# A change to a kernel

A Trainium2 kernel in raw Bass. Each change is traced through the code before it is run; then its result is given, and at the end why.

## The inputs

From the reference program:

~~~python
kernel_name = 'mk_conv_seq_d1_conv_nchw256_r2_2ba782'
_drawn_inputs = setup_inputs
def setup_inputs(seed: int=0):
    np.random.seed(seed)
    _w = jnp.asarray
    def _rec_inputs():
        import jax
        import jax.numpy as jnp
        _gk = jax.random.key(seed)
        x = -0.0002928 + 1 * jax.random.normal(jax.random.fold_in(_gk, 1), (4, 128, 32, 32), jnp.float32)
        return x
    x = _rec_inputs()
    def _L0_conv_setup():
        import jax, jax.numpy as jnp
        import numpy as np
        GN_GROUPS = 8
        GN_EPS = 1e-05
        def _group_norm(x, w, b):
            B, C, H, W = x.shape
            g = x.reshape(B, GN_GROUPS, C // GN_GROUPS, H * W)
            mean = g.mean(axis=(2, 3), keepdims=True)
            var = g.var(axis=(2, 3), keepdims=True)
            g = (g - mean) * jax.lax.rsqrt(var + GN_EPS)
            h = g.reshape(B, C, H * W)
            return h * w[None, :, None] + b[None, :, None]
        key = jax.random.key(seed)
        ks = jax.random.split(key, 11)
        B, C, H, W = (4, 128, 32, 32)
        s = 1.0 / np.sqrt(C)
        inp = {'x': jax.random.normal(ks[0], (B, C, H, W), dtype=jnp.float32), 'gn_w': jnp.ones((C,), jnp.float32), 'gn_b': jnp.zeros((C,), jnp.float32), 'qw': jax.random.normal(ks[1], (C, C), jnp.float32) * s, 'qb': jnp.zeros((C,), jnp.float32), 'kw': jax.random.normal(ks[2], (C, C), jnp.float32) * s, 'kb': jnp.zeros((C,), jnp.float32), 'vw': jax.random.normal(ks[3], (C, C), jnp.float32) * s, 'vb': jnp.zeros((C,), jnp.float32), 'pw': jax.random.normal(ks[4], (C, C), jnp.float32) * s, 'pb': jnp.zeros((C,), jnp.float32)}
        return inp
    _L0_conv_all = _L0_conv_setup()
    _L0_conv_in = {k: v for k, v in _L0_conv_all.items() if k in ('gn_w', 'gn_b', 'qw', 'qb', 'kw', 'kb', 'vw', 'vb', 'pw', 'pb')}
    del _L0_conv_all
    return {'x': x, 'L0_conv_gn_w': _L0_conv_in['gn_w'], 'L0_conv_gn_b': _L0_conv_in['gn_b'], 'L0_conv_qw': _L0_conv_in['qw'], 'L0_conv_qb': _L0_conv_in['qb'], 'L0_conv_kw': _L0_conv_in['kw'], 'L0_conv_kb': _L0_conv_in['kb'], 'L0_conv_vw': _L0_conv_in['vw'], 'L0_conv_vb': _L0_conv_in['vb'], 'L0_conv_pw': _L0_conv_in['pw'], 'L0_conv_pb': _L0_conv_in['pb']}
def setup_inputs(seed=0):
    import zlib
    import numpy as np
    out = dict(_drawn_inputs(seed))
    spreads = {'L0_conv_gn_w': (1.0, 0.2),
     'L0_conv_gn_b': (0.0, 0.1),
     'L0_conv_qb': (0.0, 0.734),
     'L0_conv_kb': (0.0, 0.8),
     'L0_conv_vb': (0.0, 0.1),
     'L0_conv_pb': (0.0, 0.1)}
    factors = {}
    for name, (base, spread) in spreads.items():
        noise = np.random.default_rng([zlib.crc32(name.encode()), seed]).standard_normal(out[name].shape)
        drawn = base * np.exp(spread * noise) if base else spread * noise
        out[name] = jnp.asarray(drawn.astype(out[name].dtype))
    for name, factor in factors.items():
        out[name] = (out[name] * factor).astype(out[name].dtype)
    return out
~~~

## The kernel

This version passes the check below. Parts that the changes do not touch are left out, as marked.

~~~python
from contextlib import ExitStack
import concourse.bass as bass
from concourse import mybir
from concourse.alu_op_type import AluOpType as ALU
F32 = mybir.dt.float32
F32R = mybir.dt.float32r
ACT = mybir.ActivationFunctionType
P = 128
Q = 32
NQ = P // Q
GROUPS = 8
# ... lines 12 to 19 stand in the diff
    KT = N // P
    CQ = GC * Q
    HALVES = N // BANK
    PT = KT // 2
    VP = len(VSPLIT)
    VFIRST = [sum(VSPLIT[:k]) for k in range(VP)]
    SCALE = float(C) ** -0.5
# ... lines 27 to 36 stand in the diff
    assert B == 4 and C == P and HALVES == 2 and CH == 8 and KT == CH and sum(VSPLIT) == KT
    with ExitStack() as ctx:
        def sb(name, shape, dt=F32):
            return ctx.enter_context(nc.sbuf_tensor(name, shape, dt))
        def psum(name, shape):
# ... lines 42 to 47 stand in the diff
        GNW, GNB, QB, KB, VB, PB = range(6)
        ident = sb("ident", [P, P])
        group_mean = sb("group_mean", [P, P])
        deviation = sb("deviation", [P, P])
        minus_half = sb("minus_half", [P, 1])
        warm = sb("warm", [P, 1])
        wa_hi = sb("wa_hi", [P, P], F32R)
        wa_lo = sb("wa_lo", [P, P], F32R)
        wpv = sb("wpv", [P, P + 3])
        g_bias = wpv[:, P + 1:P + 2]
        row_const = wpv[:, P + 2:P + 3]
        out_bias = sb("out_bias", [P, 1])
        bn = sb("bn", [P, HALVES, 6])
        chan = sb("chan", [P, 2])
        neg_mean = sb("neg_mean", [P, 1])
        cvar = sb("cvar", [P, 1])
        gvar = sb("gvar", [P, 1])
        rstd = sb("rstd", [P, 1])
        gscale = sb("gscale", [P, 1])
        gshift = sb("gshift", [P, 1])
        h = sb("h", [P, N])
        h_hi = sb("h_hi", [P, 2, N], F32R)
        h_lo = sb("h_lo", [P, 2, N], F32R)
        g_hi = sb("g_hi", [P, N], F32R)
        g_lo = sb("g_lo", [P, N], F32R)
        v = sb("v", [P, 3, KT, P])
# ... lines 74 to 94 stand in the diff
        bn_ready, chan_ready, dmean_psum, neg_mean_ready = map(sem, ("bn_ready", "chan_ready", "dmean_psum", "neg_mean_ready"))
        cvar_ready, gvar_psum, gvar_ready, rstd_ready = map(sem, ("cvar_ready", "gvar_psum", "gvar_ready", "rstd_ready"))
        gscale_ready, gshift_ready = map(sem, ("gscale_ready", "gshift_ready"))
        h0_ready = [sem(f"h0_ready{f}") for f in range(HALVES)]
        h_ready, h_hi_ready, h0_lo_ready, h_lo_ready = map(sem, ("h_ready", "h_hi_ready", "h0_lo_ready", "h_lo_ready"))
# ... lines 100 to 181 stand in the diff
                if b == 0:
                    pe.wait_ge(h0_lo_ready, f + 1)
                else:
                    pe.wait_ge(h_lo_ready, b)
                pe.matmul(to, wa_hi[:, :], h_lo[:, b % 2, cs], start=False, stop=True).then_inc(g_psum, 1)
            def value_tiles(b, k):
                if b == 0 and k == 0:
# ... lines 189 to 196 stand in the diff
                        pe.wait_ge(h0_ready[1], 1)
                    pe.wait_ge(v_ready, VP * b + k)
                    pe.wait_ge(row_ready, VP * b + k)
                for u in range(VSPLIT[k]):
                    t = VFIRST[k] + u
                    last = pe.matmul(A1[:, PW1 * u:PW1 * (u + 1)], h[:, P * t:P * (t + 1)], wpv[:, 0:PW1], start=True, stop=True)
                last.then_inc(v_psum, 1)
            def scores(c):
                b, i = c // CH, c % CH
                if c == 0:
# ... lines 207 to 209 left out
                    pe.wait_ge(h_hi_ready, HALVES)
                    pe.wait_ge(h0_lo_ready, HALVES)
                elif i == 0 or c == 1 or i == GC:
                    half = 2 if i == GC else 1
                    pe.wait_ge(g_hi_ready, HALVES * b + half)
                    pe.wait_ge(g_lo_ready, HALVES * b + half)
                if c > 1:
                    pe.wait_ge(rowmin_ready, c - 1)
                qs = slice(P * i, P * (i + 1))
                for f in range(HALVES):
                    ks = slice(BANK * f, BANK * (f + 1))
                    pe.matmul(S[:, c % 2, ks], g_hi[:, qs], h_hi[:, b % 2, ks], start=True, stop=False)
                    pe.matmul(S[:, c % 2, ks], g_hi[:, qs], h_lo[:, b % 2, ks], start=False, stop=False)
                for f in range(HALVES):
# ... lines 224 to 277 stand in the diff
                b, i = c // CH, c % CH
                scores(c)
                if i == 0:
                    value_tiles(b, 1)
                    if b < L:
                        group_deviations(b + 1)
                if i == 1:
                    project_g(b, 1)
                    if b < L:
# ... lines 287 to 306 stand in the diff
                act.wait_ge(gshift_ready, b + 1)
                if b > 1:
                    act.wait_ge(scores_psum, CH * (b - 1))
                cs = slice(BANK * f0, BANK * f1)
                act.activation(h_hi[:, b % 2, cs], x_sb[:, b, cs], ACT.Identity, bias=gshift[:, :], scale=gscale[:, :])\
                   .then_inc(h_hi_ready, f1 - f0)
            def normalize(b):
                act.wait_ge(v_psum, VP * b)
                act.activation(h[:, :], x_sb[:, b, :], ACT.Identity, bias=gshift[:, :], scale=gscale[:, :]).then_inc(h_ready, 1)
            def round_g(b, f):
                act.wait_ge(g_psum, HALVES * b + f + 1)
                if b > 0:
                    act.wait_ge(scores_psum, CH * (b - 1) + GC * (f + 1))
                if b == 0 and f == 0:
# ... lines 321 to 328 stand in the diff
                act.activation(g_hi[:, 0:P], ACC[:, 0, 0:P], ACT.Identity, bias=g_bias).then_inc(g0_hi_first, 1)
            def copy_v(b, k):
                act.wait_ge(v_psum, VP * b + k + 1)
                if b > 2:
                    act.wait_ge(part_done, CH * (b - 2))
                n = VSPLIT[k]
# ... lines 335 to 359 stand in the diff
            for c in range(STEPS):
                b, i = c // CH, c % CH
                if i == 0:
                    copy_v(b, 1)
                if i == 1:
                    round_g(b, 1)
                if i == 2:
                    copy_v(b, 2)
                if i == 3 and b < L:
# ... lines 369 to 382 stand in the diff
                if b == 0:
                    dve.wait_ge(x0_loaded[f], 16)
                else:
                    dve.wait_ge(x1_loaded if b == 1 else xs_loaded, 16)
                    dve.wait_ge(chan_ready, b)
                dve.bn_stats(bn[:, f, :], x_sb[:, b, BANK * f:BANK * (f + 1)]).then_inc(bn_ready, 1)
            def channel_stats(b):
                dve.wait_ge(bn_ready, HALVES * (b + 1))
                if b > 0:
                    dve.wait_ge(dmean_psum, b)
                    dve.wait_ge(cvar_ready, b)
                    dve.wait_ge(neg_mean_ready, b)
                dve.bn_aggr(chan[:, :], bn[:, :, :].rearrange("p a b -> p (a b)")).then_inc(chan_ready, 1)
            def channel_vars(b):
# ... lines 397 to 400 left out
                dve.scalar_tensor_tensor(cvar[:, :], A0[:, 0:1], A0[:, 0:1], chan[:, 1:2], ALU.mult, ALU.add).then_inc(cvar_ready, 1)
                dve.tensor_tensor(neg_mean[:, :], A0[:, 0:1], chan[:, 0:1], ALU.subtract).then_inc(neg_mean_ready, 1)
            def group_var(b):
# ... lines 404 to 406 left out
                dve.tensor_scalar(gvar[:, :], A0[:, 2:3], EPS, None, ALU.add).then_inc(gvar_ready, 1)
            def shift(b):
                dve.wait_ge(gscale_ready, b + 1)
                dve.wait_ge(neg_mean_ready, b + 1)
                if b > 1:
                    dve.wait_ge(h_ready, b - 1)
                    dve.wait_ge(h_hi_ready, HALVES * b)
                if b == 1:
                    dve.wait_ge(h0_ready[1], 1)
                    dve.wait_ge(h_hi_ready, HALVES)
                dve.scalar_tensor_tensor(gshift[:, :], neg_mean[:, :], gscale[:, :], cols[:, GNB:GNB + 1], ALU.mult, ALU.add)\
                   .then_inc(gshift_ready, 1)
            def split_h0(f):
                dve.wait_ge(h0_ready[f], 1)
                dve.wait_ge(h_hi_ready, f + 1)
                cs = slice(BANK * f, BANK * (f + 1))
                dve.tensor_tensor(h_lo[:, 0, cs], h[:, cs], h_hi[:, 0, cs].bitcast(F32), ALU.subtract).then_inc(h0_lo_ready, 1)
            def split_g(b, f):
                dve.wait_ge(g_hi_ready, HALVES * b + f + 1)
                cs = slice(BANK * f, BANK * (f + 1))
                if b == 0 and f == 0:
# ... lines 428 to 435 stand in the diff
                dve.scalar_tensor_tensor(g_lo[:, 0:P], ACC[:, 0, 0:P], g_bias, g_hi[:, 0:P].bitcast(F32), ALU.add, ALU.subtract)\
                   .then_inc(g0_lo_first, 1)
            def row_terms(b, k):
                n, t0 = VSPLIT[k], VFIRST[k]
                tiles = A1[:, 0:PW1 * n].rearrange("p (t c) -> p t c", t=n)
                dve.wait_ge(v_ready, VP * b + k + 1)
                if b > 1:
                    dve.wait_ge(rowmin_ready, CH * (b - 1))
                dve.tensor_scalar(row_term[:, b % 2, t0:t0 + n], tiles[:, :, P], row_const, None, ALU.add).then_inc(row_ready, 1)
            def drain_scores(c):
                b, i = c // CH, c % CH
                dve.wait_ge(scores_psum, c + 1)
# ... lines 448 to 483 stand in the diff
            channel_stats(0)
            channel_vars(0)
            group_var(0)
            half_stats(1, 0)
            dve.wait_ge(wa_hi_ready, 1)
            dve.scalar_tensor_tensor(wa_lo[:, :], product_a, -SCALE, wa_hi[:, :].bitcast(F32), ALU.mult, ALU.subtract)\
               .then_inc(wa_lo_ready, 1)
            dve.wait_ge(cols_loaded, 16)
            shift(0)
            cs0 = slice(0, BANK)
            dve.wait_ge(gshift_ready, 1)
            dve.tensor_scalar(h[:, cs0], x_sb[:, 0, cs0], gscale[:, :], gshift[:, :], ALU.mult, ALU.add).then_inc(h0_ready[0], 1)
            split_h0(0)
# ... lines 497 to 506 stand in the diff
                    channel_vars(b + 1)
                if i == 2 and b < L:
# ... lines 509 to 521 stand in the diff
                    split_g(b, 1)
                if i == 2:
                    row_terms(b, 2)
                if i == 6 and b < L:
                    split_g(b + 1, 0)
                if i == 7 and b < L:
                    row_terms(b + 1, 0)
                if i == 7 and b < L - 1:
# ... lines 530 to 542 stand in the diff
                pool.wait_ge(gvar_ready, b + 1)
                if b == 1:
                    pool.wait_ge(h0_ready[0], 1)
                    pool.wait_ge(h_hi_ready, HALVES)
                if b > 1:
                    pool.wait_ge(h_ready, b - 1)
                    pool.wait_ge(h_hi_ready, HALVES * b)
                pool.tensor_tensor(rstd[:, :], gvar[:, :], minus_half[:, :], ALU.pow).then_inc(rstd_ready, 1)
                pool.wait_ge(rstd_ready, b + 1)
                pool.tensor_tensor(gscale[:, :], rstd[:, :], cols[:, GNW:GNW + 1], ALU.mult).then_inc(gscale_ready, 1)
            def split_h(b):
                pool.wait_ge(h_ready, b)
                pool.wait_ge(h_hi_ready, HALVES * (b + 1))
# ... lines 556 to 565 stand in the diff
                               pattern=[[-1, P]], channel_multiplier=1).then_inc(ident_ready, 1)
            gm = group_mean[:, :].rearrange("p (g c) -> p g c", g=GROUPS)
            pool.memset(group_mean[:, :], 1.0 / CPG).then_inc(gm_ready, 1)
            pool.wait_ge(gm_ready, 1)
            pool.affine_select(out=gm, in_=gm, compare_op=ALU.is_ge, fill=0.0, base=0,
# ... lines 571 to 576 left out
            pool.tensor_tensor(deviation[:, :], ident[:, :], group_mean[:, :], ALU.subtract).then_inc(dev_ready, 1)
            pool.wait_ge(half_ready, 1)
            pool.wait_ge(cols_loaded, 16)
            group_scale(0)
            pool.wait_ge(gshift_ready, 1)
            pool.tensor_scalar(h[:, BANK:N], x_sb[:, 0, BANK:N], gscale[:, :], gshift[:, :], ALU.mult, ALU.add)\
                .then_inc(h0_ready[1], 1)
            for c in range(STEPS):
# ... lines 585 to 595 stand in the diff
    import concourse.bacc as bacc
    from concourse.bass_utils import run_bass_kernel_spmd
    B, C, H, W = x.shape
    given = {
        "x": np.asarray(x).reshape(B, C, H * W),
        "vectors": np.stack([L0_conv_gn_w, L0_conv_gn_b, L0_conv_qb, L0_conv_kb, L0_conv_vb, L0_conv_pb], axis=1),
        "weights": np.stack([L0_conv_qw, L0_conv_kw, np.transpose(L0_conv_pw), L0_conv_vw]),
# ... lines 603 to 605 left out
    ins = {n: nc.dram_tensor(n, a.shape, mybir.dt.from_np(a.dtype), kind="ExternalInput").ap()
           for n, a in arrays.items()}
    out = nc.dram_tensor("out", arrays["x"].shape, F32, kind="ExternalOutput").ap()
    build(nc, **ins, out=out)
    got = run_bass_kernel_spmd(nc, [arrays], core_ids=[0])
    return got.results[0]["out"].reshape(B, C, H, W)
~~~

## The check

Each version is built for the chip and then run in the instruction-level simulator with its race detector on. The run must end, and the outputs must be finite and agree with the reference within bounds. A version can fail by a data race, a semaphore race, a deadlock, NaN or inf, wrong values, a read of memory that it has not written, or a refusal by the build. The simulator fills memory that was never written with NaN and refuses most reads of bytes that still belong to an earlier tile.

## Change 1, to the kernel above

~~~diff
--- before.py
+++ after.py
@@ -12,8 +12,10 @@
 EPS = 1e-5
 BANK = 512
 GC = 4
+VSPLIT = (3, 3, 2)
+SETS = (2, 2, 4, 4, 4, 4, 4, 4, 2, 2)
+FIRST_UNIT_STEPS = (3, 5, 7, 9)
 LAG = 7
-VSPLIT = (3, 3, 2)
 def build(nc, x, vectors, weights, out):
     B, C, N = x.shape
     CH = N // P
@@ -27,10 +29,11 @@
     CPG = C // GROUPS
     STEPS = B * CH
     L = B - 1
-    NG = STEPS // GC
-    MOVED_GROUPS = NG - 1
-    DIRECT = GC * MOVED_GROUPS
-    UNITS = GC * MOVED_GROUPS
+    NS = len(SETS)
+    LS = NS - 1
+    FIRST = [sum(SETS[:k]) for k in range(NS)]
+    DIRECT = FIRST[LS]
+    SPREAD_BY_DMA = NS - 2
     UW = 2 * CQ
     PN = 2 * P
     PW1 = P + 1
@@ -42,6 +45,22 @@
             return ctx.enter_context(nc.psum_tensor(name, shape, F32))
         def sem(name):
             return ctx.enter_context(nc.semaphore(name))
+        def set_of(c):
+            n = max(k for k in range(NS) if FIRST[k] <= c)
+            return n, c - FIRST[n]
+        def is_direct(c):
+            return c < SETS[0] or c >= DIRECT
+        def direct_number(c):
+            return c if c < SETS[0] else c - DIRECT + SETS[0]
+        def columns(n):
+            b, i = FIRST[n] // CH, FIRST[n] % CH
+            return b, slice(P * i, P * (i + SETS[n]))
+        def divided_in(c):
+            for n in range(1, NS):
+                last = FIRST[n] - 1
+                if c == (FIRST_UNIT_STEPS[last] + (2 if n == 1 else 1) if last < GC else last + LAG + 1):
+                    return n - 1
+            return None
         w_in = sb("w_in", [P, 4, P])
         QW, KW, PW, VW = range(4)
         cols = sb("cols", [P, 6])
@@ -74,21 +93,25 @@
         row_term = sb("row_term", [P, 2, CH])
         s_sb = sb("s_sb", [P, 3, N])
         rowmin = sb("rowmin", [P, CH])
-        den = sb("den", [P, CH])
-        rden = sb("rden", [P, CH])
-        pT = sb("pT", [P, 2, NQ, KT, CQ])
-        blocks = [sb("blocks0", [P, NQ, KT, GC, Q]), sb("blocks1", [P, NQ, KT, GC, Q])]
+        den = sb("den", [P, 2, GC])
+        rden = sb("rden", [P, 2, GC])
+        rden_rows = sb("rden_rows", [GC, 2, P])
+        rden_bc = sb("rden_bc", [P, 2, BANK])
+        xb = sb("xb", [P, B, N])
+        pT = sb("pT", [P, 2, GC * N])
+        blocks = sb("blocks", [P, 2, GC * N])
         x_sb = sb("x_sb", [P, B, N])
-        pair_T = sb("pair_T", [P, 2, KT, 2, P])
+        pair_T = sb("pair_T", [P, KT, 2, P])
+        row_store = nc.dram_tensor("row_store", [SPREAD_BY_DMA, BANK], F32, kind="Internal").ap()
         S = psum("S", [P, 2, N])
         ACC = psum("ACC", [P, 2, BANK])
         A0 = psum("A0", [P, BANK])
         A1 = psum("A1", [P, BANK])
-        pair_out = [ACC[:, 1, 0:PN], S[:, 1, 0:PN]]
+        sums = [A0[:, 0:PN]] + [ACC[:, n % 2, 0:P * SETS[n]] for n in range(1, LS)] + [S[:, 1, 0:PN]]
         PROD_V, PROD_ROW, PROD_G, PROD_C, PROD_B = 0, P, P + 1, P + 2, P + 3
         product_a = S[:, 0, 0:P]
         x0_loaded = [sem(f"x0_loaded{f}") for f in range(HALVES)]
-        x1_loaded, xs_loaded, w_loaded, cols_loaded = map(sem, ("x1_loaded", "xs_loaded", "w_loaded", "cols_loaded"))
+        x1_loaded, xs_loaded, w_loaded, w_vp_loaded, cols_loaded = map(sem, ("x1_loaded", "xs_loaded", "w_loaded", "w_vp_loaded", "cols_loaded"))
         ident_ready, gm_ready, dev_ready, half_ready = map(sem, ("ident_ready", "gm_ready", "dev_ready", "half_ready"))
         prod_psum, wa_hi_ready, wa_lo_ready = map(sem, ("prod_psum", "wa_hi_ready", "wa_lo_ready"))
         wpv_ready, bias_ready = map(sem, ("wpv_ready", "bias_ready"))
@@ -100,82 +123,109 @@
         g0_hi_first, g0_lo_first = map(sem, ("g0_hi_first", "g0_lo_first"))
         g_psum, g_hi_ready, g_lo_ready = map(sem, ("g_psum", "g_hi_ready", "g_lo_ready"))
         v_psum, v_ready, row_ready = map(sem, ("v_psum", "v_ready", "row_ready"))
+        xb_ready = sem("xb_ready")
         scores_psum, rowmin_ready, probs_ready, blocks_ready = map(sem, ("scores_psum", "rowmin_ready", "probs_ready", "blocks_ready"))
         moved = [[sem(f"moved{k}_{a}") for a in range(NQ)] for k in range(2)]
         MOVED = 16 * NQ
         part_done = sem("part_done")
-        rden_ready, normed_ready = map(sem, ("rden_ready", "normed_ready"))
-        out_ready, stored = map(sem, ("out_ready", "stored"))
-        tp_psum, pair_done = map(sem, ("tp_psum", "pair_done"))
+        rden_ready, rows_psum, rows_ready, rows_stored = map(sem, ("rden_ready", "rows_psum", "rows_ready", "rows_stored"))
+        rows_spread = [sem(f"rows_spread{k}") for k in range(2)]
+        bc_psum, bc_ready = map(sem, ("bc_psum", "bc_ready"))
+        normed_ready, out_ready, tail_out_ready, stored = map(sem, ("normed_ready", "out_ready", "tail_out_ready", "stored"))
+        tp_psum = sem("tp_psum")
         pair_ready = [sem(f"pair_ready{f}") for f in range(HALVES)]
-        pair_out_ready = sem("pair_out_ready")
+        def moved_view(n):
+            return pT[:, n % 2, 0:SETS[n] * N].rearrange("p (a t n) -> p a t n", a=NQ, t=KT)
+        def blocks_view(n):
+            return blocks[:, n % 2, 0:SETS[n] * N].rearrange("p (j t c q) -> p j t c q", j=NQ, t=KT, c=SETS[n])
         block = ctx.enter_context(nc.Block())
         @block.sync
         def _(sp):
-            def move_group(g):
-                sp.wait_ge(blocks_ready, GC * (g + 1))
-                if g > 1:
-                    sp.wait_ge(part_done, GC * (g - 1))
+            def move_set(n):
+                sp.wait_ge(blocks_ready, FIRST[n + 1] - SETS[0])
+                if n > 2:
+                    sp.wait_ge(part_done, FIRST[n - 1])
                 for a in range(NQ):
                     for j in range(NQ):
-                        sp.dma_start(pT[Q * j:Q * (j + 1), g % 2, a].rearrange("p t n -> p (t n)"),
-                                     blocks[g % 2][Q * a:Q * (a + 1), j].rearrange("p t c q -> p (t c q)"))\
-                          .then_inc(moved[g % 2][a], 16)
-            def store_group(g):
-                sp.wait_ge(out_ready, g + 1)
-                b, f = g // 2, g % 2
-                sp.dma_start(out[b, :, BANK * f:BANK * (f + 1)], x_sb[:, b, BANK * f:BANK * (f + 1)]).then_inc(stored, 16)
+                        sp.dma_start(moved_view(n)[Q * j:Q * (j + 1), a].rearrange("p t n -> p (t n)"),
+                                     blocks_view(n)[Q * a:Q * (a + 1), j].rearrange("p t c q -> p (t c q)"))\
+                          .then_inc(moved[n % 2][a], 16)
+            def spread_rows(n):
+                sp.wait_ge(rows_ready, n + 1)
+                sp.dma_start(row_store[n, 0:P * SETS[n]].rearrange("(c q) -> c q", q=P), rden_rows[0:SETS[n], n % 2, :])\
+                  .then_inc(rows_stored, 16)
+                sp.wait_ge(rows_stored, 16 * (n + 1))
+                if n > 1:
+                    sp.wait_ge(out_ready, n - 1)
+                sp.dma_start(rden_bc[:, n % 2, 0:P * SETS[n]], row_store[n:n + 1, 0:P * SETS[n]].to_broadcast([P, P * SETS[n]]))\
+                  .then_inc(rows_spread[n % 2], 16)
+            def store_set(n):
+                if n < SPREAD_BY_DMA:
+                    sp.wait_ge(out_ready, n + 1)
+                else:
+                    sp.wait_ge(tail_out_ready, n - SPREAD_BY_DMA + 1)
+                b, cs = columns(n)
+                sp.dma_start(out[b, :, cs], xb[:, b, cs]).then_inc(stored, 16)
             for f in range(HALVES):
                 cs = slice(BANK * f, BANK * (f + 1))
                 sp.dma_start(x_sb[:, 0, cs], x[0, :, cs]).then_inc(x0_loaded[f], 16)
+            sp.wait_ge(x0_loaded[0], 16)
             sp.dma_start(x_sb[:, 1, :], x[1]).then_inc(x1_loaded, 16)
             sp.dma_start(x_sb[:, 2:B, :], x[2:B].rearrange("b c n -> c b n")).then_inc(xs_loaded, 16)
-            for g in range(MOVED_GROUPS):
-                move_group(g)
-                if g > 2:
-                    store_group(g - 3)
-            for g in range(MOVED_GROUPS - 3, MOVED_GROUPS - 1):
-                store_group(g)
-            for r in range(2):
-                sp.wait_ge(pair_out_ready, r + 1)
-                cs = slice(BANK + PN * r, BANK + PN * (r + 1))
-                sp.dma_start(out[L, :, cs], x_sb[:, L, cs]).then_inc(stored, 16)
-                if r == 0:
-                    store_group(MOVED_GROUPS - 1)
-            sp.wait_ge(stored, 16 * (MOVED_GROUPS + 2))
+            spread_rows(0)
+            move_set(1)
+            spread_rows(1)
+            store_set(0)
+            for n in range(2, LS - 1):
+                move_set(n)
+                if n > 2:
+                    store_set(n - 2)
+                spread_rows(n)
+            move_set(LS - 1)
+            for n in range(LS - 3, NS):
+                store_set(n)
+            sp.wait_ge(stored, 16 * NS)
         @block.tensor
         def _(pe):
             def group_deviations(b):
                 pe.wait_ge(chan_ready, b + 1)
                 if b > 0:
                     pe.wait_ge(gvar_ready, b)
+                if b == 2:
+                    pe.wait_ge(normed_ready, 1)
                 pe.matmul(A0[:, 0:1], deviation[:, :], chan[:, 0:1], start=True, stop=True).then_inc(dmean_psum, 1)
             def group_vars(b):
                 pe.wait_ge(cvar_ready, b + 1)
                 pe.wait_ge(neg_mean_ready, b + 1)
                 pe.matmul(A0[:, 2:3], group_mean[:, :], cvar[:, :], start=True, stop=True).then_inc(gvar_psum, 1)
-            def query_key_products():
+            def query_key_product():
                 pe.wait_ge(w_loaded, 16)
+                pe.matmul(product_a, w_in[:, QW, :], w_in[:, KW, :], start=True, stop=True).then_inc(prod_psum, 1)
+            def value_products():
                 pe.wait_ge(cols_loaded, 16)
-                pe.matmul(product_a, w_in[:, QW, :], w_in[:, KW, :], start=True, stop=True).then_inc(prod_psum, 1)
+                pe.wait_ge(w_vp_loaded, 16)
                 pe.matmul(A1[:, PROD_G:PROD_G + 1], w_in[:, KW, :], cols[:, QB:QB + 1], start=True, stop=True)
+                keep_warm(1)
                 pe.matmul(A1[:, PROD_ROW:PROD_ROW + 1], w_in[:, QW, :], cols[:, KB:KB + 1], start=True, stop=True)
+                keep_warm(1)
                 pe.matmul(A1[:, PROD_C:PROD_C + 1], cols[:, QB:QB + 1].to_broadcast([P, P]), cols[:, KB:KB + 1], start=True, stop=True)
-            def value_products():
-                pe.matmul(A1[:, PROD_V:PROD_V + P], w_in[:, VW, :], w_in[:, PW, :], start=True, stop=True)
-                pe.matmul(A1[:, PROD_B:PROD_B + 1], w_in[:, PW, :], cols[:, VB:VB + 1], start=True, stop=True).then_inc(prod_psum, 1)
+                keep_warm(1)
+                pe.matmul(A1[:, PROD_B:PROD_B + 1], w_in[:, PW, :], cols[:, VB:VB + 1], start=True, stop=True)
+                pe.matmul(A1[:, PROD_V:PROD_V + P], w_in[:, VW, :], w_in[:, PW, :], start=True, stop=True).then_inc(prod_psum, 1)
             def keep_warm(n):
                 for _ in range(n):
                     pe.matmul(S[:, 0, BANK:BANK + P], ident[:, :], ident[:, :], start=True, stop=True)
             def project_g(b, f):
-                to = ACC[:, f, :] if b == 0 else A1[:, :]
+                to = ACC[:, 0, :] if b == 0 and f == 0 else A1[:, :]
                 cs = slice(BANK * f, BANK * (f + 1))
-                if b == 0:
+                if b == 0 and f == 0:
                     pe.wait_ge(wa_hi_ready, 1)
                     pe.wait_ge(wa_lo_ready, 1)
                 else:
                     pe.wait_ge(v_ready, VP * b if f == 0 else VP * b + 2)
                     pe.wait_ge(row_ready, VP * b if f == 0 else VP * b + 2)
+                    if f == 0:
+                        pe.wait_ge(rows_ready, 2 * b)
                 pe.wait_ge(h_hi_ready, HALVES * b + f + 1)
                 pe.matmul(to, wa_hi[:, :], h_hi[:, b % 2, cs], start=True, stop=False)
                 pe.matmul(to, wa_lo[:, :], h_hi[:, b % 2, cs], start=False, stop=False)
@@ -189,8 +239,9 @@
                     pe.wait_ge(wpv_ready, 2)
                     pe.wait_ge(bias_ready, 1)
                     pe.wait_ge(h0_ready[0], 1)
-                elif k == 0 or k == 2 and b > 0:
-                    pe.wait_ge(h_ready, b)
+                elif k == 0 or k == 2:
+                    if b > 0:
+                        pe.wait_ge(h_ready, b)
                     pe.wait_ge(g_lo_ready, HALVES * b + 1 + k // 2)
                 else:
                     if b == 0 and k == 1:
@@ -224,54 +275,82 @@
                     ks = slice(BANK * f, BANK * (f + 1))
                     last = pe.matmul(S[:, c % 2, ks], g_lo[:, qs], h_hi[:, b % 2, ks], start=False, stop=True)
                 last.then_inc(scores_psum, 1)
-            def value_part(m):
-                g, u = m // GC, m % GC
-                b, pair, half = g // 2, u // 2, u % 2
+            def turn_rden(n):
+                b = FIRST[n + 1] // CH if n > 1 else 0
+                pe.wait_ge(rden_ready, n + 1)
+                pe.wait_ge(v_ready, VP * (b + 1))
+                pe.wait_ge(row_ready, VP * (b + 1))
+                if n > 0:
+                    pe.wait_ge(rows_ready, n)
+                pe.transpose(A1[0:SETS[n], 0:P], rden[:, n % 2, 0:SETS[n]], ident[:, :]).then_inc(rows_psum, 1)
+            def broadcast_rden(n):
+                pe.wait_ge(rden_ready, n + 1)
+                pe.wait_ge(rowmin_ready, STEPS - 1)
+                for c in range(SETS[n]):
+                    last = pe.transpose(S[:, 0, BANK * (n % 2) + P * c:BANK * (n % 2) + P * (c + 1)],
+                                        rden[:, n % 2, c:c + 1].to_broadcast([P, P]), ident[:, :])
+                last.then_inc(bc_psum, 1)
+            def direct_unit(n, half):
+                if half == 0:
+                    for f in range(HALVES):
+                        pe.wait_ge(pair_ready[f], 2 if n == 0 else 4)
+                    pe.wait_ge(v_ready, VP if n == 0 else VP * B)
+                    if n == 0:
+                        pe.wait_ge(gvar_ready, 2)
+                for t in range(PT * half, PT * (half + 1)):
+                    last = pe.matmul(sums[n], v[:, FIRST[n] // CH % 3, t, :], pair_T[:, t].rearrange("p d q -> p (d q)"),
+                                     start=(t == 0), stop=(t == KT - 1))
+                last.then_inc(part_done, 1)
+            def moved_unit(n, u):
+                b, size = FIRST[n] // CH, SETS[n]
+                a0, width, half = (2 * (u // 2), 2, u % 2) if size == GC else (0, NQ, u)
                 if u == 0:
                     pe.wait_ge(v_ready, VP * (b + 1))
-                    if g > 1:
-                        pe.wait_ge(out_ready, g - 1)
-                    if g == 0:
+                    if n > 2:
+                        pe.wait_ge(normed_ready, n - 1)
+                    else:
+                        for f in range(HALVES):
+                            pe.wait_ge(pair_ready[f], 2)
+                if half == 0:
+                    for a in range(a0, a0 + width):
+                        pe.wait_ge(moved[n % 2][a], MOVED * ((n + 1) // 2))
+                to = sums[n].rearrange("p (a n) -> p a n", a=NQ)[:, a0:a0 + width]
+                for t in range(PT * half, PT * (half + 1)):
+                    last = pe.matmul(to, v[:, b % 3, t, :], moved_view(n)[:, a0:a0 + width, t, :], start=(t == 0), stop=(t == KT - 1))
+                last.then_inc(part_done, 1)
+            def value_unit(m):
+                n, u = set_of(m)
+                if n in (0, LS):
+                    direct_unit(n, u)
+                else:
+                    moved_unit(n, u)
+            def transpose_probs(c):
+                k = direct_number(c)
+                pe.wait_ge(probs_ready, c + 1)
+                for f in range(HALVES):
+                    to = (ACC[:, f, :] if c < SETS[0] else (A1, A0)[f])
+                    if c == 0:
                         pe.wait_ge(g_lo_ready, HALVES)
-                if half == 0:
-                    for a in (2 * pair, 2 * pair + 1):
-                        pe.wait_ge(moved[g % 2][a], MOVED * (g // 2 + 1))
-                to = ACC[:, g % 2, :].rearrange("p (c a q) -> p a c q", c=GC, a=NQ)[:, 2 * pair:2 * pair + 2]
-                for w in range(PT):
-                    t = PT * half + w
-                    last = pe.matmul(to, v[:, b % 3, t, :], pT[:, g % 2, 2 * pair:2 * pair + 2, t, :].rearrange("p a (c q) -> p a c q", c=GC), start=(t == 0), stop=(t == KT - 1))
-                last.then_inc(part_done, 1)
-            def transpose_probs(c):
-                pe.wait_ge(normed_ready, c + 1)
-                for f in range(HALVES):
-                    to = (A1, A0)[f]
-                    if c == DIRECT and f == 0:
-                        pe.wait_ge(v_ready, VP * B)
-                        pe.wait_ge(row_ready, VP * B)
-                    if c == DIRECT and f == 1:
+                    if c == DIRECT:
+                        pe.wait_ge(rows_ready, SPREAD_BY_DMA)
                         pe.wait_ge(gvar_ready, B)
-                    if c > DIRECT:
-                        pe.wait_ge(pair_ready[f], c - DIRECT)
+                        pe.wait_ge(part_done, SETS[0])
+                    if k > 0:
+                        pe.wait_ge(pair_ready[f], k)
                     for w in range(PT):
                         t = PT * f + w
                         last = pe.transpose(to[:, P * w:P * (w + 1)], s_sb[:, c % 3, P * t:P * (t + 1)], ident[:, :])
                     last.then_inc(tp_psum, 1)
-            def value_pair(r):
-                for f in range(HALVES):
-                    pe.wait_ge(pair_ready[f], 2 * (r + 1))
-                pe.wait_ge(out_ready, MOVED_GROUPS - 1)
-                to = pair_out[r]
-                for t in range(KT):
-                    last = pe.matmul(to, v[:, L % 3, t, :], pair_T[:, r, t].rearrange("p d q -> p (d q)"), start=(t == 0), stop=(t == KT - 1))
-                last.then_inc(pair_done, 1)
             pe.wait_ge(ident_ready, 2)
-            keep_warm(8)
+            keep_warm(9)
             pe.wait_ge(dev_ready, 1)
             group_deviations(0)
-            query_key_products()
+            keep_warm(1)
+            query_key_product()
+            keep_warm(1)
             group_vars(0)
             value_products()
-            keep_warm(6)
+            keep_warm(5)
             project_g(0, 0)
             value_tiles(0, 0)
             for c in range(STEPS):
@@ -287,20 +366,28 @@
                         group_vars(b + 1)
                 if i == 2:
                     value_tiles(b, 2)
+                if i == 3 and (b == 0 or c > CH):
+                    turn_rden(2 * b if b > 0 else 0)
+                if i == 5:
+                    turn_rden(2 * b + 1)
                 if i == 6 and b < L:
                     project_g(b + 1, 0)
                 if i == 7 and b < L:
                     value_tiles(b + 1, 0)
-                if c > DIRECT:
+                if c > 0 and is_direct(c - 1):
                     transpose_probs(c - 1)
-                if LAG <= c < UNITS + LAG:
-                    value_part(c - LAG)
-            value_part(STEPS - LAG)
+                if c in FIRST_UNIT_STEPS:
+                    value_unit(FIRST_UNIT_STEPS.index(c))
+                if c >= LAG + GC:
+                    value_unit(c - LAG)
+            value_unit(STEPS - LAG)
             transpose_probs(STEPS - 1)
-            for m in range(STEPS - LAG + 1, UNITS):
-                value_part(m)
-            value_pair(0)
-            value_pair(1)
+            for m in range(STEPS - LAG + 1, FIRST[LS - 1]):
+                value_unit(m)
+            broadcast_rden(LS - 1)
+            broadcast_rden(LS)
+            for m in range(FIRST[LS - 1], STEPS):
+                value_unit(m)
         @block.scalar
         def _(act):
             def normalize_hi(b, f0, f1):
@@ -321,8 +408,7 @@
                     act.wait_ge(g0_lo_first, 1)
                     act.activation(g_hi[:, P:BANK], ACC[:, 0, P:BANK], ACT.Identity, bias=g_bias).then_inc(g_hi_ready, 1)
                     return
-                frm = ACC[:, f, :] if b == 0 else A1[:, :]
-                act.activation(g_hi[:, BANK * f:BANK * (f + 1)], frm, ACT.Identity, bias=g_bias).then_inc(g_hi_ready, 1)
+                act.activation(g_hi[:, BANK * f:BANK * (f + 1)], A1[:, :], ACT.Identity, bias=g_bias).then_inc(g_hi_ready, 1)
             def round_first_g():
                 act.wait_ge(g_psum, 1)
                 act.wait_ge(wpv_ready, 1)
@@ -335,25 +421,41 @@
                 act.copy(v[:, b % 3, VFIRST[k]:VFIRST[k] + n, :],
                          A1[:, 0:PW1 * n].rearrange("p (t c) -> p t c", t=n)[:, :, 0:P]).then_inc(v_ready, 1)
             def exponentials(c):
+                n, k = set_of(c)
                 act.wait_ge(rowmin_ready, c + 1)
+                if n > 1 and k == 0:
+                    act.wait_ge(rden_ready, n - 1)
                 act.activation(s_sb[:, c % 3, :], s_sb[:, c % 3, :], ACT.Exp, bias=rowmin[:, c % CH:c % CH + 1], scale=-1.0,
-                               accum_out=den[:, c % CH:c % CH + 1]).then_inc(probs_ready, 1)
+                               accum_out=den[:, n % 2, k:k + 1]).then_inc(probs_ready, 1)
+            def copy_rows(n):
+                act.wait_ge(rows_psum, n + 1)
+                if n > 1:
+                    act.wait_ge(rows_stored, 16 * (n - 1))
+                act.copy(rden_rows[0:SETS[n], n % 2, :], A1[0:SETS[n], 0:P]).then_inc(rows_ready, 1)
+            def copy_rden(n):
+                act.wait_ge(bc_psum, n - SPREAD_BY_DMA + 1)
+                act.wait_ge(out_ready, n - 1)
+                act.copy(rden_bc[:, n % 2, 0:PN], S[:, 0, BANK * (n % 2):BANK * (n % 2) + PN]).then_inc(bc_ready, 1)
             def copy_pair(c):
-                r, d = (c - DIRECT) // 2, c % 2
-                act.wait_ge(tp_psum, HALVES * (c - DIRECT) + 1)
-                act.copy(pair_T[:, r, 0:PT, d, :], A1[:, :].rearrange("p (t q) -> p t q", t=PT)).then_inc(pair_ready[0], 1)
+                k = direct_number(c)
+                act.wait_ge(tp_psum, HALVES * k + 1)
+                if c == DIRECT:
+                    act.wait_ge(part_done, SETS[0])
+                frm = ACC[:, 0, :] if c < SETS[0] else A1[:, :]
+                act.copy(pair_T[:, 0:PT, c % 2, :], frm.rearrange("p (t q) -> p t q", t=PT)).then_inc(pair_ready[0], 1)
             act.dma_start(cols[:, :], vectors).then_inc(cols_loaded, 16)
-            act.dma_start(w_in[:, :, :], weights.rearrange("n a b -> a n b")).then_inc(w_loaded, 16)
+            act.dma_start(w_in[:, 0:2, :], weights[0:2].rearrange("n a b -> a n b")).then_inc(w_loaded, 16)
             act.wait_ge(half_ready, 1)
             act.activation(warm[:, :], minus_half[:, :], ACT.Exp)
+            act.dma_start(w_in[:, 2:4, :], weights[2:4].rearrange("n a b -> a n b")).then_inc(w_vp_loaded, 16)
             act.wait_ge(prod_psum, 1)
             act.mul(wa_hi[:, :], product_a, -SCALE).then_inc(wa_hi_ready, 1)
+            for f in range(HALVES):
+                normalize_hi(0, f, f + 1)
             act.wait_ge(prod_psum, 2)
             act.mul(wpv[:, P:P + 3], A1[:, PROD_ROW:PROD_ROW + 3], -SCALE).then_inc(wpv_ready, 1)
             act.copy(wpv[:, 0:P], A1[:, PROD_V:PROD_V + P]).then_inc(wpv_ready, 1)
             act.activation(out_bias[:, :], A1[:, PROD_B:PROD_B + 1], ACT.Identity, bias=cols[:, PB:PB + 1]).then_inc(bias_ready, 1)
-            for f in range(HALVES):
-                normalize_hi(0, f, f + 1)
             round_first_g()
             round_g(0, 0)
             copy_v(0, 0)
@@ -369,14 +471,20 @@
                     normalize_hi(b + 1, 0, HALVES)
                 if i == 4 and b < L:
                     normalize(b + 1)
+                if i == 4:
+                    copy_rows(2 * b if b > 0 else 0)
+                if i == 6:
+                    copy_rows(2 * b + 1)
                 if i == 6 and b < L:
                     round_g(b + 1, 0)
                 if i == 7 and b < L:
                     copy_v(b + 1, 0)
-                if c > DIRECT:
+                if c > 0 and is_direct(c - 1):
                     copy_pair(c - 1)
                 exponentials(c)
             copy_pair(STEPS - 1)
+            copy_rden(LS - 1)
+            copy_rden(LS)
         @block.vector
         def _(dve):
             def half_stats(b, f):
@@ -428,8 +536,7 @@
                     dve.scalar_tensor_tensor(g_lo[:, P:BANK], ACC[:, 0, P:BANK], g_bias, g_hi[:, P:BANK].bitcast(F32), ALU.add, ALU.subtract)\
                        .then_inc(g_lo_ready, 1)
                     return
-                frm = ACC[:, f, :] if b == 0 else A1[:, :]
-                dve.scalar_tensor_tensor(g_lo[:, cs], frm, g_bias, g_hi[:, cs].bitcast(F32), ALU.add, ALU.subtract)\
+                dve.scalar_tensor_tensor(g_lo[:, cs], A1[:, :], g_bias, g_hi[:, cs].bitcast(F32), ALU.add, ALU.subtract)\
                    .then_inc(g_lo_ready, 1)
             def split_first_g():
                 dve.wait_ge(g0_hi_first, 1)
@@ -448,36 +555,50 @@
                 if i in VFIRST:
                     dve.wait_ge(row_ready, VP * b + VFIRST.index(i) + 1)
                 if c > 2:
-                    if c - 3 < DIRECT:
-                        dve.wait_ge(blocks_ready, c - 2)
+                    if is_direct(c - 3):
+                        dve.wait_ge(tp_psum, HALVES * (direct_number(c - 3) + 1))
                     else:
-                        dve.wait_ge(tp_psum, HALVES * (c - 2 - DIRECT))
+                        dve.wait_ge(blocks_ready, c - 2 - SETS[0])
                 dve.tensor_scalar(s_sb[:, c % 3, :], S[:, c % 2, :], row_term[:, b % 2, i:i + 1], None, ALU.add, ALU.min,
                                   accum_out=rowmin[:, i:i + 1]).then_inc(rowmin_ready, 1)
             def transpose_blocks(c):
-                g, k = c // GC, c % GC
-                dve.wait_ge(normed_ready, c + 1)
-                if g > 1 and k == 0:
+                n, k = set_of(c)
+                dve.wait_ge(probs_ready, c + 1)
+                if n > 2 and k == 0:
                     for a in range(NQ):
-                        dve.wait_ge(moved[g % 2][a], MOVED * (g // 2))
-                dve.transpose(blocks[g % 2][:, :, :, k, :].rearrange("p j t q -> p t j q"),
+                        dve.wait_ge(moved[n % 2][a], MOVED * ((n - 1) // 2))
+                dve.transpose(blocks_view(n)[:, :, :, k, :].rearrange("p j t q -> p t j q"),
                               s_sb[:, c % 3, :].rearrange("p (t j q) -> p t j q", t=KT, j=NQ)).then_inc(blocks_ready, 1)
-            def invert_denominator(c):
-                dve.wait_ge(probs_ready, c + 1)
-                dve.reciprocal(rden[:, c % CH:c % CH + 1], den[:, c % CH:c % CH + 1]).then_inc(rden_ready, 1)
-            def finish(g):
-                b, f = g // 2, g % 2
-                dve.wait_ge(part_done, GC * (g + 1))
-                xs = x_sb[:, b, BANK * f:BANK * (f + 1)]
-                dve.scalar_tensor_tensor(xs, ACC[:, g % 2, :], out_bias[:, :], xs, ALU.add, ALU.add).then_inc(out_ready, 1)
+            def invert_denominators(n):
+                dve.wait_ge(probs_ready, FIRST[n] + SETS[n])
+                if n > 1:
+                    dve.wait_ge(rows_psum, n - 1)
+                dve.reciprocal(rden[:, n % 2, 0:SETS[n]], den[:, n % 2, 0:SETS[n]]).then_inc(rden_ready, 1)
+            def divide(n):
+                dve.wait_ge(part_done, FIRST[n] + SETS[n])
+                if n < SPREAD_BY_DMA:
+                    dve.wait_ge(rows_spread[n % 2], 16 * (n // 2 + 1))
+                else:
+                    dve.wait_ge(bc_ready, n - SPREAD_BY_DMA + 1)
+                by_rden = rden_bc[:, n % 2, 0:P * SETS[n]]
+                if n in (0, LS):
+                    dve.tensor_tensor(by_rden, sums[n], by_rden, ALU.mult).then_inc(normed_ready, 1)
+                else:
+                    by_rden = by_rden.rearrange("p (c a q) -> p a c q", c=SETS[n], a=NQ)
+                    dve.tensor_tensor(by_rden, sums[n].rearrange("p (a c q) -> p a c q", a=NQ, c=SETS[n]), by_rden, ALU.mult)\
+                       .then_inc(normed_ready, 1)
+            def add_residual(n):
+                b, cs = columns(n)
+                dve.wait_ge(normed_ready, n + 1)
+                dve.wait_ge(xb_ready, b + 1)
+                dve.tensor_tensor(xb[:, b, cs], rden_bc[:, n % 2, 0:P * SETS[n]], xb[:, b, cs], ALU.add).then_inc(tail_out_ready, 1)
             def copy_pair(c):
-                r, d = (c - DIRECT) // 2, c % 2
-                dve.wait_ge(tp_psum, HALVES * (c - DIRECT) + 2)
-                dve.tensor_copy(pair_T[:, r, PT:KT, d, :], A0[:, :].rearrange("p (t q) -> p t q", t=PT)).then_inc(pair_ready[1], 1)
-            def finish_pair(r):
-                dve.wait_ge(pair_done, r + 1)
-                xs = x_sb[:, L, BANK + PN * r:BANK + PN * (r + 1)]
-                dve.scalar_tensor_tensor(xs, pair_out[r], out_bias[:, :], xs, ALU.add, ALU.add).then_inc(pair_out_ready, 1)
+                k = direct_number(c)
+                dve.wait_ge(tp_psum, HALVES * (k + 1))
+                if c == DIRECT:
+                    dve.wait_ge(part_done, SETS[0])
+                frm = ACC[:, 1, :] if c < SETS[0] else A0[:, :]
+                dve.tensor_copy(pair_T[:, PT:KT, c % 2, :], frm.rearrange("p (t q) -> p t q", t=PT)).then_inc(pair_ready[1], 1)
             dve.memset(minus_half[:, :], -0.5).then_inc(half_ready, 1)
             half_stats(0, 0)
             half_stats(0, 1)
@@ -497,10 +618,10 @@
             split_h0(1)
             dve.wait_ge(wpv_ready, 1)
             split_first_g()
+            half_stats(1, 1)
             split_g(0, 0)
+            channel_stats(1)
             row_terms(0, 0)
-            half_stats(1, 1)
-            channel_stats(1)
             for c in range(STEPS):
                 b, i = c // CH, c % CH
                 if i == 1 and b < L:
@@ -509,13 +630,13 @@
                     group_var(b + 1)
                 if i == 3 and b < L:
                     shift(b + 1)
-                if c > 0:
-                    invert_denominator(c - 1)
-                if c > LAG + GC - 1 and (c - LAG) % GC == 0:
-                    finish((c - LAG) // GC - 1)
+                if divided_in(c) is not None:
+                    divide(divided_in(c))
                 drain_scores(c)
-                if 0 < c <= DIRECT:
+                if c > 0 and not is_direct(c - 1):
                     transpose_blocks(c - 1)
+                if c in FIRST[1:]:
+                    invert_denominators(FIRST.index(c) - 1)
                 if i == 0:
                     row_terms(b, 1)
                 if i == 1:
@@ -530,13 +651,14 @@
                     half_stats(b + 2, 0)
                     half_stats(b + 2, 1)
                     channel_stats(b + 2)
-                if c > DIRECT:
+                if c > 0 and is_direct(c - 1):
                     copy_pair(c - 1)
-            invert_denominator(STEPS - 1)
+            invert_denominators(LS)
             copy_pair(STEPS - 1)
-            finish(MOVED_GROUPS - 1)
-            finish_pair(0)
-            finish_pair(1)
+            for n in range(SPREAD_BY_DMA - 1, NS):
+                divide(n)
+                if n >= SPREAD_BY_DMA:
+                    add_residual(n)
         @block.gpsimd
         def _(pool):
             def group_scale(b):
@@ -556,10 +678,17 @@
                 if b > 1:
                     pool.wait_ge(scores_psum, CH * (b - 1))
                 pool.tensor_tensor(h_lo[:, b % 2, :], h[:, :], h_hi[:, b % 2, :].bitcast(F32), ALU.subtract).then_inc(h_lo_ready, 1)
-            def normalize_probs(c):
-                pool.wait_ge(rden_ready, c + 1)
-                pool.tensor_scalar(s_sb[:, c % 3, :], s_sb[:, c % 3, :], rden[:, c % CH:c % CH + 1], 1.0, ALU.mult, ALU.mult)\
-                    .then_inc(normed_ready, 1)
+            def add_bias(b):
+                if b == 0:
+                    pool.wait_ge(bias_ready, 1)
+                else:
+                    pool.wait_ge(x1_loaded if b == 1 else xs_loaded, 16)
+                pool.tensor_scalar(xb[:, b, :], x_sb[:, b, :], 1.0, out_bias[:, :], ALU.mult, ALU.add).then_inc(xb_ready, 1)
+            def add_residual(n):
+                b, cs = columns(n)
+                pool.wait_ge(normed_ready, n + 1)
+                pool.wait_ge(xb_ready, b + 1)
+                pool.tensor_tensor(xb[:, b, cs], rden_bc[:, n % 2, 0:P * SETS[n]], xb[:, b, cs], ALU.add).then_inc(out_ready, 1)
             pool.memset(ident[:, :], 0.0).then_inc(ident_ready, 1)
             pool.wait_ge(ident_ready, 1)
             pool.affine_select(out=ident[:, :], in_=ident[:, :], compare_op=ALU.not_equal, fill=1.0, base=0,
@@ -585,11 +714,13 @@
                 b, i = c // CH, c % CH
                 if i == 2 and b < L:
                     group_scale(b + 1)
+                if c in (1, 3, 6, 7):
+                    add_bias((1, 3, 6, 7).index(c))
                 if i == 4 and b < L:
                     split_h(b + 1)
-                if c > 0:
-                    normalize_probs(c - 1)
-            normalize_probs(STEPS - 1)
+                if divided_in(c) is not None:
+                    add_residual(divided_in(c))
+            add_residual(SPREAD_BY_DMA - 1)
 def kernel(x, L0_conv_gn_w, L0_conv_gn_b, L0_conv_qw, L0_conv_qb, L0_conv_kw, L0_conv_kb,
            L0_conv_vw, L0_conv_vb, L0_conv_pw, L0_conv_pb):
     import numpy as np
~~~

### Trace

1. The diff in order.
   - Constants: `SETS`, `FIRST_UNIT_STEPS`; `FIRST`, `DIRECT`, `SPREAD_BY_DMA`.
   - Helpers: `set_of`, `is_direct`, `direct_number`, `columns`, `divided_in`.
   - Buffers: `den`/`rden` [P,2,GC], `rden_rows`, `rden_bc`, `xb`, flat `pT`/`blocks`, smaller `pair_T`, DRAM `row_store`. `sums` maps to A0, ACC and S.
   - Semaphores: `w_vp_loaded`, `xb_ready`, rows_*, bc_*, `tail_out_ready`.
   - SP: moves, row spreads and stores per set.
   - PE: products reordered, `project_g(0,1)` into A1, `turn_rden`, `broadcast_rden`, value units.
   - ACT: `copy_rows`, `copy_rden`, early `normalize_hi`.
   - DVE: `divide`, unnormalised transposes, `invert_denominators`.
   - Pool: `add_bias`, `add_residual`.

2. Constants. `FIRST` = 0,2,4,8,12,16,20,24,28,30; NS=10, LS=9, DIRECT=30, SPREAD_BY_DMA=8. `sums` has 1+8+1 entries. `divided_in`: c=7→0, 10→1, 15→2, 19→3, 23→4, 27→5, 31→6. The tail `range(7, 10)` covers the rest. Units: m=0..3 at c=3,5,7,9; m=4..24 at c=11..31; then 25, 26, 27, 28..31. Each m occurs once, in order, so `part_done` equals `FIRST[n] + SETS[n]` when set n ends.

3. Space. The large SBUF buffers (`pT` and `blocks` 64 KiB, `xb` and `x_sb` 32, h family 20, g 8, `v` and `s_sb` 24, `pair_T` 8, `rden_bc` 4) give about 166 KiB with the small ones, under the roughly 208 usable. PSUM is 8+4+2+2 = 16 KiB, exactly eight banks as before.

4. Startup. ACT now runs `normalize_hi(0, f, f+1)` before `prod_psum` 2. It needs `gshift_ready`, which DVE gives after `wa_hi_ready`; ACT issued that first. PE's `group_vars(0)` comes before `value_products`, so nothing circular. The increment now sits on the PROD_V matmul; the skill's tensor page says matmuls complete in program order, so it covers the four before it. `keep_warm` writes the second bank of `S[:, 0]`, apart from `product_a`. `channel_stats(1)` moved earlier still waits `dmean_psum`, `cvar_ready`, `neg_mean_ready` at 1.

5. Bank A1 now has many tenants. Sequence for b=0: value(0,0), value(0,1) at c=0, `project_g(0,1)` at c=1 (waits `v_ready` and `row_ready` 2), value(0,2) at c=2 (waits `g_lo_ready` 2), turn 0 at c=3 (both at 3), turn 1 at c=5 (`rows_ready` 1), `project_g(1,0)` at c=6 (`rows_ready` 2), value(1,0) at c=7 (`g_lo_ready` 3). For b=1, turn 2 at c=11 takes b = `FIRST[3]//CH` = 1 and waits `v_ready` 6; turn 3 at c=13 waits `rows_ready` 3; `project_g(2,0)` waits 4. At b=3, turn 7 at c=29 has `FIRST[8]//CH` = 3. `transpose_probs(30)` waits `rows_ready` 8. Every reader is drained before the next write.

6. Bank A0. Can the set 0 sum collide with statistics? `group_deviations(1)` and `group_vars(1)` are at c=0,1; unit 0 at c=3 waits `gvar_ready` 2. The next statistics write, at c=8, has `if b == 2: pe.wait_ge(normed_ready, 1)`. No A0 matmul lies between units 0 and 1, so the accumulation bits survive. `transpose_probs(30)` waits `gvar_ready` 4. Closed.

7. ACC. `transpose_probs(0)` waits `g_lo_ready` 2, so the first projection is drained. Its third party is `split_g(0, 1)` at DVE c=1, fed by ACT `round_g(0,1)`, which precedes ACT's `copy_pair(0)`; no cycle. Set 1 (ACC bank 1) and set 2 (bank 0) wait `pair_ready` 2; set 3 waits `normed_ready` 2, set 8 waits 7. For size 4, pair a0=0 finishes before the start flag of a0=2 clears the bank's bits, which the PSUM page says touches bits, not data.

8. `s_sb` reuse. `drain_scores(3)` waits `tp_psum` 2, c=4 waits 4, c=5 waits `blocks_ready` 1 (that is, block 2), c=31 waits 27 (block 28). `blocks_ready` totals 28, and `move_set(8)` waits 30−2=28.

9. Moved slots. Slot 1 takes sets 1,3,5,7; slot 0 takes 2,4,6,8. PE waits 64·((n+1)//2): 1,1,2,2,3,3,4,4 times 64. DVE reuse waits 64·((n−1)//2): set 3→1, set 4→1, set 8→3. `pT` reuse waits `part_done` of `FIRST[n-1]`, so set n−2 is consumed. Can a later set's DMA fill an earlier wait? `move_set(3)` needs `blocks_ready` 10 and `part_done` 4, after both earlier waiters passed. Closed.

10. Layout. A block of query quarter a and key quarter j lands at partitions 32j, with columns (c q) within a; the sum is (a c q), and `divide` permutes `rden_bc` from (c a q). For size 2, n=64 columns per a, total 256. The query is 128c+32a+q, which matches. One PSUM input and three free dims are legal for VectorE `tensor_tensor`. The direct sums have (d q), matching (c q).

11. Denominators. Invert n is at c=`FIRST[n+1]`: c=2,4,8,…,30, and set 9 afterwards. ACT waits `rden_ready` n−1 before refilling the `den` slot. Invert waits `rows_psum` n−1: at n=8 it needs 7, and turn 6 is at PE c=27; at n=9 it needs 8, and turn 7 is at c=29. `copy_rows(n)` waits `rows_stored` 16(n−1); SP serialises the row stores, so that count is exact. The DRAM reread waits `rows_stored` 16(n+1), the completion the DMA page asks for. `rden_bc` reuse waits `out_ready` n−1, meaning `add_residual(n-2)`.

12. SP order against deadlock. `store_set(0)` before `move_set(2)` needs DVE and Pool c=7; divide 0 needs PE c=5 and `spread_rows(0)`, already issued. Middle: `move_set(5)` follows `spread_rows(4)` (ACT c=20, PE c=19) and is needed at PE c=23. Last: `move_set(7)` follows `spread_rows(6)` (ACT c=28) and is needed at PE c=31; `move_set(8)` follows `spread_rows(7)` (ACT c=30) and needs `part_done` 24 from PE c=30. DVE c=31 needs that same count, and PE c=31 does not need DVE c=31 until after unit 24. Progress holds. Stores: 0, 1..5, 6..9, ten in all, 160.

13. Tail. `broadcast_rden` writes `S[:, 0]` after `rowmin_ready` 31, so c=30 has been drained. Does unit 30 overwrite `S[:, 1]` before c=31 is drained? PE earlier waited `probs_ready` 32 in `transpose_probs(31)`, itself behind `rowmin_ready` 32. `copy_rden(8)` and `(9)` wait `out_ready` 7 and 8; Pool's last `add_residual(7)` follows `divide(7)`, first in DVE's tail. `pair_T` reuse waits `part_done` 2 on both writers. `v` slot 0 refill waits `part_done` 8.

14. `xb`. `add_bias` at Pool c=1,3,6,7 waits `bias_ready` or the loads; `x_sb[:, 0]` is behind `gshift_ready`, hence both halves' statistics. Residual adds wait `xb_ready` b+1, on Pool too, and columns are disjoint between Pool and DVE. Value = sum·rden + x + out_bias, the earlier result; exponentials are at most 1, so the late division is benign.

15. No fault was found. The riskiest access is the A0 sum of set 0 beside the statistics matmuls, closed by `gvar_ready` 2 and `normed_ready` 1; next the A1 sharing, closed by `rows_ready` 2b. A residual risk lies in builder acceptance of the broadcast transposes and the DRAM broadcast. The forecast is a pass.

Verdict before the run: it passes the check (chance of passing: 86 in 100).

### Result

The version passed the check. It also gave the right result on a Trainium2 chip.

## Why change 1 passed

A near version failed with a semaphore race:

~~~text
SemaphoreRace: SP (I-81) increments semaphore 158:rows_spread from 16 to 32 and is not ordered after DVE (I-1254)'s wait for it >= 16, which can be met by SP (I-60) (incremented it to 16) and also by this update: on hardware the wait may pass after either.
~~~

From that version to this one:

~~~diff
--- before.py
+++ after.py
@@ -129,5 +129,6 @@
         MOVED = 16 * NQ
         part_done = sem("part_done")
-        rden_ready, rows_psum, rows_ready, rows_stored, rows_spread = map(sem, ("rden_ready", "rows_psum", "rows_ready", "rows_stored", "rows_spread"))
+        rden_ready, rows_psum, rows_ready, rows_stored = map(sem, ("rden_ready", "rows_psum", "rows_ready", "rows_stored"))
+        rows_spread = [sem(f"rows_spread{k}") for k in range(2)]
         bc_psum, bc_ready = map(sem, ("bc_psum", "bc_ready"))
         normed_ready, out_ready, tail_out_ready, stored = map(sem, ("normed_ready", "out_ready", "tail_out_ready", "stored"))
@@ -158,5 +159,5 @@
                     sp.wait_ge(out_ready, n - 1)
                 sp.dma_start(rden_bc[:, n % 2, 0:P * SETS[n]], row_store[n:n + 1, 0:P * SETS[n]].to_broadcast([P, P * SETS[n]]))\
-                  .then_inc(rows_spread, 16)
+                  .then_inc(rows_spread[n % 2], 16)
             def store_set(n):
                 if n < SPREAD_BY_DMA:
@@ -577,5 +578,5 @@
                 dve.wait_ge(part_done, FIRST[n] + SETS[n])
                 if n < SPREAD_BY_DMA:
-                    dve.wait_ge(rows_spread, 16 * (n + 1))
+                    dve.wait_ge(rows_spread[n % 2], 16 * (n // 2 + 1))
                 else:
                     dve.wait_ge(bc_ready, n - SPREAD_BY_DMA + 1)
~~~

The most fragile point is the count that tells `divide(n)` that its `rden_bc` slot has landed. SP issues `spread_rows(0)`, `move_set(1)`, then `spread_rows(1)`. The guard `sp.wait_ge(out_ready, n - 1)` applies only for n > 1, so nothing puts the second spread after DVE's wait in `divide(0)`, and nothing puts it after the first spread's increments.

With one `rows_spread`, set 0 waits for 16 while spread 1 may move the count from 16 to 32. That is the message's case: the increment is "not ordered after DVE (I-1254)'s wait for it >= 16". The DMA skill page gives the chip's reason: the 16 increments come from engines that finish independently, so two DMAs in flight on one semaphore can fill a count before the first has landed.

Here `.then_inc(rows_spread[n % 2], 16)` gives sets 0 and 1 separate semaphores. Spread 2 is the next on slot 0 and waits `out_ready` 1. That comes from `add_residual(0)`, which waits `normed_ready` 1, made after the wait in `divide(0)`. In general spread n waits for `add_residual(n-2)`, so each semaphore has one spread outstanding against its waiter. The target 16·(n//2+1) gives 16, 16, 32, 32, 48, 48, 64, 64 for n = 0 to 7, matching four spreads per slot.

The trace in hindsight. The forecast was right, but the deciding risk was only half closed. Step 11 found the ordering edge, "`rden_bc` reuse waits `out_ready` n−1", yet applied it to the bytes alone. No step recounted the `rows_spread` targets or asked whether spread 1 could meet the wait in `divide(0)`; step 9 asked that question only for `moved`.

One detail is false. Step 13 says "`divide(7)`, first in DVE's tail"; `invert_denominators(LS)` and `copy_pair(STEPS - 1)` come before it. The conclusion there is unaffected.

Step 15's doubt about the broadcast transposes and the DRAM broadcast was a guess about the builder. The result settles it: the build took both, and the chip run gave the right values.

To carry over. When a change adds a double-buffered DMA whose completions are counted, check whether the DMA for the other slot is ordered neither after the first slot's waiter nor after the increments which that waiter counts. If it is ordered after neither, give each slot its own semaphore, recount the targets per slot, and find the wait that orders the next DMA on that slot.
